# A change to a kernel

A Trainium2 kernel in raw Bass. Each change is traced through the code before it is run; then its result is given, and at the end why.

## The kernel

This version passes the check below. Parts that the changes do not touch are left out, as marked.

~~~python
from contextlib import ExitStack
import concourse.bass as bass
from concourse import mybir
ALU = mybir.AluOpType
ACT = mybir.ActivationFunctionType
AX = mybir.AxisListType
F32 = mybir.dt.float32
BF16 = mybir.dt.bfloat16
I32 = mybir.dt.int32
P = 128
DEBUG = False
def build(nc, t_in, out, dbg=None):
    N, D = t_in["x"].shape
    E = t_in["src"].shape[0]
    HID = t_in["wqkvs"].shape[1]
    LS, LT = t_in["wlr"].shape[0], t_in["wqkvs"].shape[0]
    FF = t_in["w1t"].shape[2]
    HEADS = 8
    DH = HID // HEADS
    VW = DH + 1
    KV = HID + HEADS * VW
    FC = FF // P
    T = -(-N // P)
    NP = T * P
    LAST = N - (T - 1) * P
    DUMMY = NP
    CH = 8
    CH_LOG = 3
    NB = 4
    GMAX = T + E // CH + NB
    EJ = -(-E // P)
    EL = E - (P - 1) * EJ
# ... lines 33 to 38 stand in the diff
        def sb(name, shape, dt=F32):
            return ctx.enter_context(nc.sbuf_tensor(name, shape, dt))
# ... lines 41 to 44 left out
        def dram(name, shape, dt=F32):
            return nc.dram_tensor(name, shape, dt, kind="Internal").ap()
        src_run = dram("src_run", (2 * E + CH,), I32)
# ... lines 48 to 53 left out
        ident = sb("ident", [P, P])
        upper = sb("upper", [P, P])
        iota64_i = sb("iota64_i", [P, 64], I32)
        iota64 = sb("iota64", [P, 64], BF16)
        iota8 = sb("iota8", [P, CH])
# ... lines 59 to 65 stand in the diff
        inv_cnt = sb("inv_cnt", [P, T])
        chunks_f = sb("chunks_f", [32, 4])
# ... lines 68 to 97 left out
        ids = sb("ids", [P, NB, CH], I32)
        xs = pool_a[:, 0:NB * CH * D].rearrange("p (u s d) -> p u s d", u=NB, s=CH)
        kv = pool_a[:, :].rearrange("p (u s d) -> p u s d", u=NB, s=CH)
        xp = pool_b[:, 0:T * D].rearrange("p (t d) -> p t d", d=D)
        kvn = pool_b[:, :].rearrange("p (t d) -> p t d", d=KV)
        x0 = sb("x0", [P, T, D])
# ... lines 104 to 107 left out
        wlr = sb("wlr", [P, LS, D])
        bl_bc = sb("bl_bc", [P, LS, D])
        floors = sb("floors", [P, LS])
        wi = sb("wi", [D, HID])
        wqkvs = sb("wqkvs", [P, LT, 4 * HID])
        w1 = sb("w1", [P, FF])
# ... lines 114 to 124 stand in the diff
        b1 = sb("b1", [P, FC])
        h_all = sb("h_all", [P, T, HID])
        q_all = sb("q_all", [P, T, HID])
        r_all = sb("r_all", [P, T, HID])
        y_all = sb("y_all", [P, T, D])
        q_t = sb("q_t", [P, HID])
        prod = sb("prod", [P, CH, HID])
# ... lines 132 to 165 stand in the diff
        ids_ld = [sem(f"ids_ld{u}") for u in range(NB)]
        rows_ld = [sem(f"rows_ld{u}") for u in range(NB)]
        def base(eng, t):
            return eng.value_load(meta[0:1, bass.ds(t, 1)], min_val=0, max_val=GMAX)
        def chunk_total(eng):
            return eng.value_load(meta[0:1, T:T + 1], min_val=NB, max_val=GMAX)
        def wait_count(eng, semaphore, count):
            eng.wait_ge(semaphore, count)
            eng.sem_inc(S["past_wait"], 1)
        block = ctx.enter_context(nc.Block())
        @block.sync
        def _(sp):
            sp.dma_start(src_run[0:E].rearrange("(a b) -> a b", a=625),
                         t_in["src"].rearrange("(a b) -> a b", a=625)).then_inc(S["src_ld"], 16)
            sp.dma_start(xtab[0:N, :], t_in["x"]).then_inc(S["src_ld"], 16)
            sp.wait_ge(S["dst_free"], 1)
            sp.dma_start(dst_i[0:P - 1, :], t_in["dst"][0:(P - 1) * EJ].rearrange("(p j) -> p j", j=EJ)).then_inc(S["dst_ld"], 16)
            sp.dma_start(dst_i[P - 1:P, 0:EL], t_in["dst"][(P - 1) * EJ:E].rearrange("(p j) -> p j", p=1)).then_inc(S["dst_ld"], 16)
# ... lines 184 to 192 stand in the diff
                sp.dma_start(tile[:, :, :], t_in[name].rearrange("l k n -> k l n")).then_inc(S["w_ld"], 16)
            for layer in range(LT):
                sp.dma_start(w2[:, layer, :, :], t_in["w2t"][layer].rearrange("(c k) n -> k c n", k=P)).then_inc(S["w_ld"], 16)
# ... lines 196 to 204 stand in the diff
            for i, t in enumerate((key_nat, off_nat, deg_nat)):
                sp.dma_start(natural[i, :].rearrange("(a b) -> a b", b=64), t[:, :]).then_inc(S["nat_st"], 16)
# ... lines 207 to 213 left out
            total = chunk_total(sp)
# ... lines 215 to 227 left out
            def feed(first, last):
                with sp.Fori(first, last) as layer:
# ... lines 230 to 232 left out
                    with sp.Fori(0, total, NB) as g:
                        q = layer * total + g
                        k = q // NB
                        for u in range(NB):
                            wait_count(sp, S["chunk_done"], q + (u + 1))
                            sp.dma_start(ids[:, u, :], slot_ids[bass.ds(g + u, 1), :, :].rearrange("a p s -> (a p) s")).then_inc(ids_ld[u], 16)
                            if u >= 2:
                                wait_count(sp, rows_ld[u - 2], 16 * CH * k + 16 * CH)
                                sp.sem_inc(S["gathered"], 1)
                            else:
                                with sp.If(g > 0):
                                    wait_count(sp, rows_ld[u + NB - 2], 16 * CH * k)
                                    sp.sem_inc(S["gathered"], 1)
                    kl = (layer + 1) * total // NB
                    for u in range(NB - 2, NB):
                        wait_count(sp, rows_ld[u], 16 * CH * kl)
                        sp.sem_inc(S["gathered"], 1)
            sp.sem_inc(S["chunk_done"], NB)
# ... lines 251 to 257 stand in the diff
            nc.gpsimd.iota(diff_i[:, :], pattern=[[1, P]], base=0, channel_multiplier=-1).then_inc(S["const_pool"], 1)
            nc.gpsimd.iota(iota64_i[:, :], pattern=[[1, 64]], base=0, channel_multiplier=0).then_inc(S["const_pool"], 1)
            nc.gpsimd.iota(node_i[:, :], pattern=[[P, T]], base=0, channel_multiplier=1).then_inc(S["const_pool"], 1)
            nc.gpsimd.iota(nodekey_i[:, :], pattern=[[-1, 64]], base=4095, channel_multiplier=-64).then_inc(S["const_pool"], 1)
            pool.wait_ge(S["rec_ready"], 1)
            for t in range(T):
                pool.indirect_dma_start(posrec, bass.IndirectOffsetOnAxis(ap=rank_i[:, t:t + 1], axis=0),
# ... lines 265 to 271 stand in the diff
            pool.wait_ge(S["meta_ready"], 1)
            total = chunk_total(pool)
            runs = src_run.rearrange("(n a) -> n a", a=1)
            with pool.Fori(0, total, NB) as g:
# ... lines 276 to 291 left out
            def store(table, rows, ready, stored, count):
                for t in range(T):
                    wait_count(pool, ready, count * T + (t + 1))
                    pool.indirect_dma_start(table, bass.IndirectOffsetOnAxis(ap=posn[:, t, 0:1], axis=0),
                                            rows[:, t, :], None).then_inc(stored, 16)
                wait_count(pool, stored, count * (16 * T) + 16 * T)
# ... lines 298 to 300 left out
            gather(LS - 1, xtab, xs)
            store(kvtab, kvn, S["kv_ready"], S["kv_st"], 0)
            with pool.Fori(LS, LS + LT - 1) as layer:
                gather(layer, kvtab, kv)
# ... lines 305 to 311 stand in the diff
        @block.vector
        def _(dve):
            nc.vector.memset(dst_i, -1).then_inc(S["dst_free"], 1)
            nc.vector.memset(zeros[:, :], 0.0).then_inc(S["const_dve"], 1)
            nc.vector.memset(floors[:, 0:LS - 1], 0.0)
            nc.vector.memset(floors[:, LS - 1:LS], -3.0e38)
# ... lines 318 to 410 left out
            total = chunk_total(dve)
            with dve.Fori(0, LS) as layer:
                with dve.Fori(0, T) as t:
# ... lines 414 to 428 left out
                    nc.vector.tensor_tensor(part[:, :], p_y[:, 0:D], bl_bc[:, bass.ds(layer, 1), :], ALU.add)
                    dve.drain()
                    nc.vector.tensor_scalar(xp[:, bass.ds(t, 1), :], part[:, :], floors[:, bass.ds(layer, 1)], None, ALU.max)
                    dve.drain().then_inc(S["x_ready"], 1)
            dve.drain()
            flat = x0[:, :, :].rearrange("p t d -> p (t d)")
# ... lines 435 to 444 stand in the diff
            nc.vector.reciprocal(rstd[:, :], std[:, :])
            dve.drain()
            for t in range(T):
# ... lines 448 to 591 stand in the diff
            act.sem_inc(S["ids_stored"], NB)
            with act.Fori(0, T) as t:
                act.drain()
                nc.scalar.activation(run_at[:, :], off_pos[:, bass.ds(t, 1)], ACT.Copy)
                with act.Fori(base(act, t), base(act, t + 1)) as g:
                    wait_count(act, S["ids_stored"], g + 1)
                    act.drain()
                    nc.scalar.activation(run_i[:, bass.ds(g % NB, 1), :], run_at[:, :], ACT.Copy).then_inc(S["run_ready"], 1)
                    nc.scalar.activation(run_at[:, :], run_at[:, :], ACT.Copy, bias=float(CH))
            with act.Fori(0, LS) as layer:
                with act.Fori(0, T) as t:
                    n = layer * T + t
                    wait_count(act, S["catt"], n + 1)
                    nc.scalar.copy(catT[:, :], p_t[:, 0:P]).then_inc(S["catc"], 1)
# ... lines 606 to 652 stand in the diff
            pe.wait_ge(S["const_dve"], 2)
            zb = zeros[:, 0:32].bitcast(BF16)
            pe.sem_inc(S["hot_used"], 2)
            nc.tensor.matmul(p_hist[0:64, 0:64], zb, zb, start=True, stop=False)
            with pe.Fori(0, EJ // (2 * JB)) as i:
                for u in range(2):
                    wait_count(pe, S["hot_ready"], 2 * i + (u + 1))
                    for j in range(JB):
                        mm = nc.tensor.matmul(p_hist[0:64, 0:64], hot_hi[u][:, j, :], hot_lo[u][:, j, :], start=False, stop=False)
                    mm.then_inc(S["hot_used"], 1)
# ... lines 663 to 669 left out
            nc.tensor.transpose(p_t[0:T, 0:P], deg_pos[:, :], ident[:, :]).then_inc(S["degT_done"], 1)
            pe.wait_ge(S["cnt_ready"], 1)
            nc.tensor.matmul(p_y[0:1, 0:T + 1], chunks_f[0:T, 1:2], upper[0:T, 0:T + 1], start=True, stop=True).then_inc(S["base_done"], 1)
            pe.wait_ge(S["w_ld"], W_LOADS)
            with pe.Fori(0, LS) as layer:
                with pe.Fori(0, T) as t:
                    n = layer * T + t
                    wait_count(pe, S["catp"], n + 1)
                    nc.tensor.transpose(p_t[:, 0:P], cat[:, :], ident[:, :]).then_inc(S["catt"], 1)
# ... lines 679 to 723 stand in the diff
    from concourse import mybir as mb
    from concourse.bass_utils import run_bass_kernel_spmd as run
    a = {k: np.asarray(v) for k, v in inputs.items()}
    turned = lambda w: np.swapaxes(w, -1, -2)
# ... lines 728 to 741 left out
    arrays, t_in = {}, {}
    for name, v in given.items():
        v = np.ascontiguousarray(v)
        arrays["in_" + name] = v
        t_in[name] = nc.dram_tensor("in_" + name, v.shape, mb.dt.from_np(v.dtype), kind="ExternalInput").ap()
# ... lines 747 to 751 left out
~~~

## The check

Each version is built for the chip and then run in the instruction-level simulator with its race detector on. The run must end, and the outputs must be finite and agree with the reference within bounds. A version can fail by a data race, a semaphore race, a deadlock, NaN or inf, wrong values, a read of memory that it has not written, or a refusal by the build. The simulator fills memory that was never written with NaN and refuses most reads of bytes that still belong to an earlier tile.

## Change 1, to the kernel above

~~~diff
--- before.py
+++ after.py
@@ -33,6 +33,9 @@
     JB = next(j for j in range(32, 0, -1) if EJ % (2 * j) == 0)
     DEG_CLAMP = 4095.0
     NEG = -1.0e30
+    ZW = 512
+    Z_STORES = 16 * (3 + -(-((E + CH) // ZW) // P))
+    G = next(g for g in (5, 4, 3, 2, 1) if T % g == 0)
     W_LOADS = 16 * (2 + LT + 2 + 1 + 6 + 2)
     ctx = ExitStack()
     with ctx:
@@ -59,7 +62,7 @@
         node_i = sb("node_i", [P, T], I32)
         nodekey_i = sb("nodekey_i", [64, 64], I32)
         nodekey = sb("nodekey", [64, 64])
-        zeros = sb("zeros", [P, 1024])
+        zeros = sb("zeros", [P, ZW])
         posn = sb("posn", [P, T, 4], I32)
         deg_pos = sb("deg_pos", [P, T])
         off_pos = sb("off_pos", [P, T])
@@ -114,11 +117,12 @@
         w2 = sb("w2", [P, LT, FC, HID])
         wo = sb("wo", [P, D])
         bi_bc = sb("bi_bc", [P, HID])
-        bqkvs_bc = sb("bqkvs_bc", [P, LT, 4 * HID])
+        ones_row = sb("ones_row", [1, P])
+        bqkvs_row = sb("bqkvs_row", [1, LT, 4 * HID])
+        b2_row = sb("b2_row", [1, LT, HID])
         wbeta_bc = sb("wbeta_bc", [P, LT, 3 * HID])
         lng_bc = sb("lng_bc", [P, LT, HID])
         lnb_bc = sb("lnb_bc", [P, LT, HID])
-        b2_bc = sb("b2_bc", [P, LT, HID])
         bo_bc = sb("bo_bc", [P, D])
         b1_row = sb("b1_row", [LT * FC, P])
         b1_all = sb("b1_all", [P, LT * FC])
@@ -132,34 +136,37 @@
         empty = sb("empty", [P, CH])
         score = sb("score", [P, HEADS, CH + 1])
         top = sb("top", [P, HEADS])
-        delta = sb("delta", [P, HEADS, CH + 1])
-        expo = sb("expo", [P, HEADS, CH + 1])
-        wv = sb("wv", [P, CH + 1, HEADS * VW])
-        acc = sb("acc", [P, HEADS * VW])
-        rden = sb("rden", [P, HEADS])
-        tri = sb("tri", [P, 3 * HID])
-        triw = sb("triw", [P, 3 * HID])
-        gate = sb("gate", [P, 4])
-        y = sb("y", [P, HID])
-        stats = sb("stats", [P, 6])
+        delta = sb("delta", [P, 2, HEADS, CH + 1])
+        expo = sb("expo", [P, 2, HEADS, CH + 1])
+        wv = sb("wv", [P, 2, CH + 1, HEADS * VW])
+        acc = sb("acc", [P, G, HEADS * VW])
+        rden = sb("rden", [P, G, HEADS])
+        tri = sb("tri", [P, G, 3, HID])
+        gate = sb("gate", [P, 4, G])
+        y = sb("y", [P, G, HID])
+        stats = sb("stats", [P, T, 6])
         mv = sb("mv", [P, T, 2])
         std = sb("std", [P, T])
         rstd = sb("rstd", [P, T])
-        h1 = sb("h1", [P, HID])
-        h1T = sb("h1T", [P, P])
-        gT = sb("gT", [P, FC, P])
-        hs = sb("hs", [P, HID])
-        hT = sb("hT", [P, P])
-        xs1 = sb("xs1", [P, D])
-        xT = sb("xT", [D, P])
-        tmp = sb("tmp", [P, HID])
+        h1 = sb("h1", [P, G, HID])
+        hs = sb("hs", [P, G, HID])
+        turned_work = sb("turned_work", [P, 2 * G * P + 2 * FC * P])
+        h1T = turned_work[:, 0:G * P]
+        hT = turned_work[:, G * P:2 * G * P]
+        gT = turned_work[:, 2 * G * P:].rearrange("p (u c k) -> p u c k", u=2, c=FC)
+        triw = turned_work[:, 0:G * 3 * HID].rearrange("p (i f) -> p i f", i=G)
         psum = [ps(f"psum{i}") for i in range(8)]
-        p_hist, p_t, p_y, p_q, p_f1, p_f2, p_t2 = psum[0:7]
+        p_hist, p_t, p_y = psum[0:3]
+        p_turn = psum[0:2]
+        p_wide = psum[2:4]
+        p_f2 = psum[4:6]
+        p_acc = psum[6]
+        p_t2 = psum[7]
         names = """const_pool const_dve dst_free dst_ld src_ld zero_st hot_ready hot_used hist_done
             pre_ready pre_done nat_ready nat_st nat_ld nat_ldb nat_turned rec_ready rec_st pos_ld deg_ready degT_done
             cnt_ready base_done meta_ready run_ready raw_in ids_ready ids_stored xgath xgot
             chunk_done gathered x_ready x_st w_ld w_free catp catt catc mm_done y_free
-            out_ready out_st past_wait ones_ready b1_done b1_used w1_ld kv_ready kv_st d_ready e_done z_ready z_done var_ready std_done h1_ready h1_turned h1T_ready f1_done g_done f2_done hs_ready hs_turned hT_ready proj_done x1_ready x1_turned xT_ready hi_done hi_ready gelu_done fvar_ready fstd_done dbg_s""".split()
+            out_ready out_st past_wait ones_ready b1_done b1_used w1_ld kv_ready kv_st d_ready e_done z_ready z_done var_ready std_done h1_ready h1_turned h1T_ready f1_done g_done f2_done hs_ready hs_turned hT_ready proj_done x1_ready x1_turned xT_ready hi_done hi_ready gelu_done fvar_ready fstd_done h_saved w_ready sum_done acc_saved o_done dbg_s""".split()
         S = {n: sem(n) for n in names}
         raw_ld = [sem(f"raw_ld{u}") for u in range(NB)]
         ids_st = [sem(f"ids_st{u}") for u in range(NB)]
@@ -184,9 +191,11 @@
             sp.wait_ge(S["const_dve"], 1)
             zi = zeros[:, :].bitcast(I32)
             n_tail = E + CH
-            rows = n_tail // 1024
-            sp.dma_start(src_run[E:E + rows * 1024].rearrange("(p j) -> p j", j=1024), zi[0:rows, :]).then_inc(S["zero_st"], 16)
-            sp.dma_start(src_run[E + rows * 1024:2 * E + CH].rearrange("(p j) -> p j", p=1), zi[0:1, 0:n_tail - rows * 1024]).then_inc(S["zero_st"], 16)
+            rows = n_tail // ZW
+            for r in range(0, rows, P):
+                m = min(P, rows - r)
+                sp.dma_start(src_run[E + r * ZW:E + (r + m) * ZW].rearrange("(p j) -> p j", j=ZW), zi[0:m, :]).then_inc(S["zero_st"], 16)
+            sp.dma_start(src_run[E + rows * ZW:2 * E + CH].rearrange("(p j) -> p j", p=1), zi[0:1, 0:n_tail - rows * ZW]).then_inc(S["zero_st"], 16)
             sp.dma_start(xtab[N:NP + 1, :], zeros[0:NP + 1 - N, 0:D]).then_inc(S["zero_st"], 16)
             sp.dma_start(kvtab[DUMMY:DUMMY + 1, :], zeros[0:1, 0:KV]).then_inc(S["zero_st"], 16)
             for tile, name in ((wlr, "wlr"), (wqkvs, "wqkvs")):
@@ -196,9 +205,11 @@
             for tile, name in ((wi, "wi"), (wo, "wo")):
                 sp.dma_start(tile[:, :], t_in[name]).then_inc(S["w_ld"], 16)
             sp.dma_start(b1_row[:, :], t_in["b1"].rearrange("l (c k) -> (l c) k", k=P)).then_inc(S["w_ld"], 16)
-            for tile, name in ((bl_bc, "bl"), (bqkvs_bc, "bqkvs"), (wbeta_bc, "wbeta"), (lng_bc, "lng"), (lnb_bc, "lnb"), (b2_bc, "b2")):
+            for tile, name in ((bl_bc, "bl"), (wbeta_bc, "wbeta"), (lng_bc, "lng"), (lnb_bc, "lnb")):
                 flat = t_in[name].rearrange("(a l) n -> a (l n)", a=1)
                 sp.dma_start(tile[:, :, :].rearrange("p l n -> p (l n)"), flat.partition_broadcast(P)).then_inc(S["w_ld"], 16)
+            for tile, name in ((bqkvs_row, "bqkvs"), (b2_row, "b2")):
+                sp.dma_start(tile[:, :, :], t_in[name].rearrange("(a l) n -> a l n", a=1)).then_inc(S["w_ld"], 16)
             for tile, name in ((bi_bc, "bi"), (bo_bc, "bo")):
                 sp.dma_start(tile[:, :], t_in[name].partition_broadcast(P)).then_inc(S["w_ld"], 16)
             sp.wait_ge(S["nat_ready"], 1)
@@ -251,7 +262,6 @@
             feed(0, LS)
             sp.sem_inc(S["f1_done"], 1)
             feed(LS, LS + LT)
-            sp.wait_ge(S["out_ready"], T)
             sp.wait_ge(S["out_st"], 16 * T)
         @block.gpsimd
         def _(pool):
@@ -265,7 +275,7 @@
                                         rec[:, t, :], None).then_inc(S["rec_st"], 16)
             pool.wait_ge(S["pos_ld"], 16)
             pool.wait_ge(S["src_ld"], 32)
-            pool.wait_ge(S["zero_st"], 64)
+            pool.wait_ge(S["zero_st"], Z_STORES)
             for t in range(T):
                 pool.indirect_dma_start(x0[:, t, :], None, xtab,
                                         bass.IndirectOffsetOnAxis(ap=posn[:, t, 0:1], axis=0)).then_inc(S["xgath"], 16)
@@ -305,7 +315,7 @@
                 scatter(layer, kvtab, kvn, S["kv_ready"], S["kv_st"], layer - (LS - 1))
             gather(LS + LT - 1, kvtab, kv)
             for t in range(T):
-                pool.wait_ge(S["out_ready"], t + 1)
+                pool.wait_ge(S["out_ready"], t // G + 1)
                 m = P if t < T - 1 else LAST
                 pool.indirect_dma_start(out, bass.IndirectOffsetOnAxis(ap=posn[0:m, t, 0:1], axis=0),
                                         y_all[0:m, t, :], None).then_inc(S["out_st"], 16)
@@ -435,10 +445,11 @@
             nc.vector.tensor_tensor(flat, flat, xp.rearrange("p t d -> p (t d)"), ALU.add)
             dve.drain()
             for t in range(T):
-                nc.vector.bn_stats(stats[:, :], x0[:, t, :])
-                dve.drain()
-                nc.vector.bn_aggr(mv[:, t, :], stats[:, :])
-                dve.drain()
+                nc.vector.bn_stats(stats[:, t, :], x0[:, t, :])
+            dve.drain()
+            for t in range(T):
+                nc.vector.bn_aggr(mv[:, t, :], stats[:, t, :])
+            dve.drain()
             nc.vector.tensor_scalar(std[:, :], mv[:, :, 1], 1e-5, None, ALU.add)
             dve.drain().then_inc(S["var_ready"], 1)
             dve.wait_ge(S["std_done"], 1)
@@ -448,144 +459,150 @@
                 nc.vector.tensor_scalar(x0[:, t, :], x0[:, t, :], mv[:, t, 0:1], rstd[:, t:t + 1], ALU.subtract, ALU.mult)
             dve.drain()
             nc.vector.memset(kvn[:, :, :], 1.0)
+            nc.vector.memset(ones_row[:, :], 1.0)
+            dve.drain().then_inc(S["ones_ready"], 1)
             dve.wait_ge(S["b1_done"], 1)
-            nc.vector.tensor_copy(b1_all[:, :], p_t2[:, 0:LT * FC]).then_inc(S["b1_used"], 1)
-            def project(t, layer, n):
-                def add(dst, c, src=None):
-                    bias = bqkvs_bc[:, bass.ds(layer, 1), c * HID:(c + 1) * HID]
-                    return nc.vector.tensor_tensor(dst, p_q[:, c * HID:(c + 1) * HID], bias, ALU.add)
-                wait_count(dve, S["proj_done"], n + 1)
-                add(tmp[:, :], 0)
-                add(kvn[:, bass.ds(t, 1), 0:HID], 1)
-                vals = kvn[:, bass.ds(t, 1), HID:KV].rearrange("p a (h w) -> p (a h) w", w=VW)[:, :, 0:DH]
-                nc.vector.tensor_tensor(vals, p_q[:, 2 * HID:3 * HID].rearrange("p (h w) -> p h w", w=DH),
-                                        bqkvs_bc[:, bass.ds(layer, 1), 2 * HID:3 * HID].rearrange("p a (h w) -> p (a h) w", w=DH), ALU.add)
-                add(r_all[:, bass.ds(t, 1), :], 3)
-                dve.drain()
-                nc.vector.tensor_scalar(q_all[:, bass.ds(t, 1), :], tmp[:, :], float(DH) ** -0.5, None, ALU.mult)
-                dve.drain().then_inc(S["kv_ready"], 1)
-            with dve.Fori(0, T) as t:
-                dve.drain()
-                nc.vector.tensor_copy(xs1[:, :], x0[:, bass.ds(t, 1), :]).then_inc(S["x1_ready"], 1)
-                wait_count(dve, S["hi_done"], t + 1)
-                nc.vector.tensor_tensor(y[:, :], p_y[:, 0:HID], bi_bc[:, :], ALU.add).then_inc(S["hi_ready"], 1)
-                wait_count(dve, S["gelu_done"], t + 1)
-                nc.vector.tensor_copy(h_all[:, bass.ds(t, 1), :], hs[:, :])
-                project(t, 0, t)
-            def attend(t, layer):
-                dve.drain()
-                nc.vector.tensor_copy(q_t[:, :], q_all[:, bass.ds(t, 1), :])
-                nc.vector.memset(score[:, :, CH], NEG)
-                nc.vector.memset(acc[:, :], 0.0)
-                with dve.Fori(base(dve, t), base(dve, t + 1)) as g:
-                    q = (layer + LS) * total + g
-                    ql = layer * total + g
-                    u = g % NB
-                    wait_count(dve, S["gathered"], q + 1)
+            nc.vector.tensor_copy(b1_all[:, :], p_t2[:, 0:LT * FC])
+            dve.drain().then_inc(S["b1_used"], 1)
+            with dve.Fori(0, T // G) as j:
+                nc.vector.tensor_copy(y[:, :, 0:D], x0[:, bass.ds(j * G, G), :])
+                dve.drain().then_inc(S["x1_ready"], 1)
+                wait_count(dve, S["hi_done"], j * G + G)
+                for i in range(G):
+                    nc.vector.tensor_tensor(h1[:, i, :], p_f2[i // 4][:, i % 4 * P:(i % 4 + 1) * P], bi_bc[:, :], ALU.add)
+                dve.drain().then_inc(S["hi_ready"], 1)
+                wait_count(dve, S["hs_ready"], j + 1)
+                nc.vector.tensor_copy(h_all[:, bass.ds(j * G, G), :], hs[:, :, :])
+                dve.drain().then_inc(S["h_saved"], 1)
+            def scores(g, ql, layer):
+                u = g % NB
+                wait_count(dve, S["gathered"], LS * total + ql + 1)
+                dve.drain()
+                nc.vector.tensor_tensor(prod[:, :, :], kv[:, bass.ds(u, 1), :, 0:HID].rearrange("p u s d -> p (u s) d"),
+                                        q_t[:, :].unsqueeze(1).to_broadcast((P, CH, HID)), ALU.mult)
+                nc.vector.tensor_scalar(empty[:, :], ids[:, bass.ds(u, 1), :], float(DUMMY), NEG, ALU.is_equal, ALU.mult)
+                dve.drain()
+                nc.vector.tensor_reduce(score[:, :, 0:CH].rearrange("p h s -> p s h"),
+                                        prod[:, :, :].rearrange("p s (h d) -> p s h d", d=DH), AX.X, ALU.add)
+                dve.drain()
+                nc.vector.tensor_tensor(score[:, :, 0:CH], score[:, :, 0:CH],
+                                        empty[:, :].unsqueeze(1).to_broadcast((P, HEADS, CH)), ALU.add)
+                dve.drain()
+                nc.vector.tensor_reduce(top[:, :], score[:, :, :], AX.X, ALU.max)
+                dve.drain()
+                nc.vector.tensor_tensor(delta[:, bass.ds(g % 2, 1), :, :].rearrange("p a h s -> p (a h) s"), score[:, :, :],
+                                        top[:, :].unsqueeze(2).to_broadcast((P, HEADS, CH + 1)), ALU.subtract).then_inc(S["d_ready"], 1)
+                dve.drain()
+                nc.vector.tensor_copy(score[:, :, CH], top[:, :])
+            def weigh(g, ql):
+                u, v = g % NB, g % 2
+                wait_count(dve, S["e_done"], ql + 1)
+                nc.vector.tensor_tensor(wv[:, bass.ds(v, 1), 0:CH, :].rearrange("p a s (h w) -> p (a s) h w", w=VW),
+                                        kv[:, bass.ds(u, 1), :, HID:KV].rearrange("p u s (h w) -> p (u s) h w", w=VW),
+                                        expo[:, bass.ds(v, 1), :, 0:CH].rearrange("p a h s -> p (a s) h").unsqueeze(3).to_broadcast((P, CH, HEADS, VW)),
+                                        ALU.mult).then_inc(S["chunk_done"], 1)
+                wait_count(dve, S["sum_done"], ql + 1)
+                nc.vector.tensor_tensor(wv[:, bass.ds(v, 1), CH, :].rearrange("p a (h w) -> p (a h) w", w=VW),
+                                        p_acc[:, 0:HEADS * VW].rearrange("p (h w) -> p h w", w=VW),
+                                        expo[:, bass.ds(v, 1), :, CH:CH + 1].rearrange("p a h s -> p (a h) s").to_broadcast((P, HEADS, VW)),
+                                        ALU.mult).then_inc(S["w_ready"], 1)
+            def attend(j, layer):
+                first = base(dve, j * G)
+                with dve.Fori(j * G, j * G + G) as t:
                     dve.drain()
-                    nc.vector.tensor_tensor(prod[:, :, :], kv[:, bass.ds(u, 1), :, 0:HID].rearrange("p u s d -> p (u s) d"),
-                                            q_t[:, :].unsqueeze(1).to_broadcast((P, CH, HID)), ALU.mult)
-                    nc.vector.tensor_scalar(empty[:, :], ids[:, bass.ds(u, 1), :], float(DUMMY), NEG, ALU.is_equal, ALU.mult)
-                    dve.drain()
-                    nc.vector.tensor_reduce(score[:, :, 0:CH].rearrange("p h s -> p s h"),
-                                            prod[:, :, :].rearrange("p s (h d) -> p s h d", d=DH), AX.X, ALU.add)
-                    dve.drain()
-                    nc.vector.tensor_tensor(score[:, :, 0:CH], score[:, :, 0:CH],
-                                            empty[:, :].unsqueeze(1).to_broadcast((P, HEADS, CH)), ALU.add)
-                    dve.drain()
-                    nc.vector.tensor_reduce(top[:, :], score[:, :, :], AX.X, ALU.max)
-                    dve.drain()
-                    nc.vector.tensor_tensor(delta[:, :, :], score[:, :, :],
-                                            top[:, :].unsqueeze(2).to_broadcast((P, HEADS, CH + 1)), ALU.subtract).then_inc(S["d_ready"], 1)
-                    wait_count(dve, S["e_done"], ql + 1)
-                    nc.vector.tensor_copy(score[:, :, CH], top[:, :])
-                    nc.vector.tensor_tensor(wv[:, 0:CH, :].rearrange("p s (h w) -> p s h w", w=VW),
-                                            kv[:, bass.ds(u, 1), :, HID:KV].rearrange("p u s (h w) -> p (u s) h w", w=VW),
-                                            expo[:, :, 0:CH].rearrange("p h s -> p s h").unsqueeze(3).to_broadcast((P, CH, HEADS, VW)),
-                                            ALU.mult).then_inc(S["chunk_done"], 1)
-                    nc.vector.tensor_tensor(wv[:, CH, :].rearrange("p (h w) -> p h w", w=VW),
-                                            acc[:, :].rearrange("p (h w) -> p h w", w=VW),
-                                            expo[:, :, CH:CH + 1].to_broadcast((P, HEADS, VW)), ALU.mult)
-                    dve.drain()
-                    nc.vector.tensor_reduce(acc[:, :], wv[:, :, :].rearrange("p s f -> p f s"), AX.X, ALU.add)
-                dve.drain()
-            def finish(t, layer, n):
-                accw = acc[:, :].rearrange("p (h w) -> p h w", w=VW)
-                nc.vector.tensor_scalar(rden[:, :], accw[:, :, DH], 1e-16, None, ALU.add)
-                nc.vector.tensor_copy(tri[:, HID:2 * HID], r_all[:, bass.ds(t, 1), :])
-                dve.drain()
-                nc.vector.reciprocal(rden[:, :], rden[:, :])
-                dve.drain()
-                nc.vector.tensor_tensor(tri[:, 0:HID].rearrange("p (h w) -> p h w", w=DH), accw[:, :, 0:DH],
-                                        rden[:, :].unsqueeze(2).to_broadcast((P, HEADS, DH)), ALU.mult)
-                dve.drain()
-                nc.vector.tensor_tensor(tri[:, 2 * HID:3 * HID], tri[:, 0:HID], tri[:, HID:2 * HID], ALU.subtract)
-                dve.drain()
-                nc.vector.tensor_tensor(triw[:, :], tri[:, :], wbeta_bc[:, bass.ds(layer, 1), :], ALU.mult)
-                dve.drain()
-                nc.vector.tensor_reduce(gate[:, 0:1], triw[:, :], AX.X, ALU.add)
+                    nc.vector.tensor_copy(q_t[:, :], q_all[:, bass.ds(t, 1), :])
+                    nc.vector.memset(score[:, :, CH], 2 * NEG)
+                    with dve.Fori(base(dve, t), base(dve, t + 1)) as g:
+                        ql = layer * total + g
+                        scores(g, ql, layer)
+                        with dve.If(g > first):
+                            weigh(g + (2 * NB - 1), ql - 1)
+                last = base(dve, j * G + G)
+                weigh(last + (2 * NB - 1), layer * total + last - 1)
+            def gate_and_norm(j, layer, m):
+                ts = bass.ds(j * G, G)
+                wait_count(dve, S["acc_saved"], m * G + (G + 1))
+                accw = acc[:, :, :].rearrange("p i (h w) -> p i h w", w=VW)
+                nc.vector.tensor_scalar(rden[:, :, :], accw[:, :, :, DH], 1e-16, None, ALU.add)
+                nc.vector.tensor_copy(tri[:, :, 1, :], r_all[:, ts, :])
+                dve.drain()
+                nc.vector.reciprocal(rden[:, :, :], rden[:, :, :])
+                dve.drain()
+                for i in range(G):
+                    nc.vector.tensor_tensor(tri[:, i, 0, :].rearrange("p (h w) -> p h w", w=DH), accw[:, i, :, 0:DH],
+                                            rden[:, i, :].unsqueeze(2).to_broadcast((P, HEADS, DH)), ALU.mult)
+                dve.drain()
+                nc.vector.tensor_tensor(tri[:, :, 2, :], tri[:, :, 0, :], tri[:, :, 1, :], ALU.subtract)
+                nc.vector.tensor_tensor(y[:, :, :], tri[:, :, 0, :], h_all[:, ts, :], ALU.add)
+                dve.drain()
+                nc.vector.tensor_tensor(triw[:, :, :], tri[:, :, :, :].rearrange("p i c f -> p i (c f)"),
+                                        wbeta_bc[:, bass.ds(layer, 1), :].to_broadcast((P, G, 3 * HID)), ALU.mult)
+                dve.drain()
+                nc.vector.tensor_reduce(gate[:, 0, :], triw[:, :, :], AX.X, ALU.add)
                 dve.drain().then_inc(S["z_ready"], 1)
-                wait_count(dve, S["z_done"], n + 1)
-                nc.vector.tensor_scalar(gate[:, 2:3], gate[:, 1:2], 1.0, None, ALU.add)
-                dve.drain()
-                nc.vector.reciprocal(gate[:, 2:3], gate[:, 2:3])
-                dve.drain()
-                nc.vector.tensor_scalar(gate[:, 3:4], gate[:, 2:3], -1.0, None, ALU.mult)
-                dve.drain()
-                nc.vector.scalar_tensor_tensor(out=y[:, :], in0=tri[:, 2 * HID:3 * HID], scalar=gate[:, 3:4], in1=tri[:, 0:HID],
-                                               op0=ALU.mult, op1=ALU.add)
-                dve.drain()
-                nc.vector.tensor_tensor(y[:, :], y[:, :], h_all[:, bass.ds(t, 1), :], ALU.add)
-                dve.drain()
-                norm(y, n + 1)
-                nc.vector.tensor_scalar(tmp[:, :], y[:, :], mv[:, 0, 0:1], rstd[:, 0:1], ALU.subtract, ALU.mult)
-                dve.drain()
-                nc.vector.tensor_tensor(tmp[:, :], tmp[:, :], lng_bc[:, bass.ds(layer, 1), :], ALU.mult)
-                dve.drain()
-                nc.vector.tensor_tensor(h1[:, :], tmp[:, :], lnb_bc[:, bass.ds(layer, 1), :], ALU.add)
+                wait_count(dve, S["z_done"], m + 1)
+                nc.vector.tensor_scalar(gate[:, 2, :], gate[:, 1, :], -1.0, -1.0, ALU.mult, ALU.add)
+                dve.drain()
+                nc.vector.reciprocal(gate[:, 3, :], gate[:, 2, :])
+                dve.drain()
+                for i in range(G):
+                    nc.vector.scalar_tensor_tensor(out=y[:, i, :], in0=tri[:, i, 2, :], scalar=gate[:, 3, i:i + 1], in1=y[:, i, :],
+                                                   op0=ALU.mult, op1=ALU.add)
+                dve.drain()
+                for i in range(G):
+                    nc.vector.bn_stats(stats[:, i, :], y[:, i, :])
+                dve.drain()
+                for i in range(G):
+                    nc.vector.bn_aggr(mv[:, i, :], stats[:, i, :])
+                dve.drain()
+                nc.vector.tensor_scalar(std[:, 0:G], mv[:, 0:G, 1], 1e-5, None, ALU.add)
+                dve.drain().then_inc(S["var_ready"], 1)
+                wait_count(dve, S["std_done"], m + 2)
+                nc.vector.reciprocal(rstd[:, 0:G], std[:, 0:G])
+                dve.drain()
+                for i in range(G):
+                    nc.vector.tensor_scalar(y[:, i, :], y[:, i, :], mv[:, i, 0:1], rstd[:, i:i + 1], ALU.subtract, ALU.mult)
+                dve.drain()
+                nc.vector.tensor_tensor(y[:, :, :], y[:, :, :], lng_bc[:, bass.ds(layer, 1), :].to_broadcast((P, G, HID)), ALU.mult)
+                dve.drain()
+                nc.vector.tensor_tensor(h1[:, :, :], y[:, :, :], lnb_bc[:, bass.ds(layer, 1), :].to_broadcast((P, G, HID)), ALU.add)
                 dve.drain().then_inc(S["h1_ready"], 1)
-                wait_count(dve, S["f2_done"], n + 1)
-                nc.vector.tensor_tensor(tmp[:, :], p_f2[:, 0:HID], b2_bc[:, bass.ds(layer, 1), :], ALU.add)
-                dve.drain()
-                nc.vector.tensor_tensor(hs[:, :], tmp[:, :], h1[:, :], ALU.add)
+            def new_states(j, m):
+                wait_count(dve, S["f2_done"], m * G + G)
+                for i in range(G):
+                    nc.vector.tensor_tensor(hs[:, i, :], p_f2[i // 4][:, i % 4 * P:(i % 4 + 1) * P], h1[:, i, :], ALU.add)
                 dve.drain().then_inc(S["hs_ready"], 1)
-            def norm(v, count):
-                nc.vector.bn_stats(stats[:, :], v[:, :])
-                dve.drain()
-                nc.vector.bn_aggr(mv[:, 0, :], stats[:, :])
-                dve.drain()
-                nc.vector.tensor_scalar(std[:, 0:1], mv[:, 0, 1:2], 1e-5, None, ALU.add)
-                dve.drain().then_inc(S["var_ready"], 1)
-                wait_count(dve, S["std_done"], count + 1)
-                nc.vector.reciprocal(rstd[:, 0:1], std[:, 0:1])
-                dve.drain()
-            with dve.Fori(0, LT - 1) as layer:
-                with dve.Fori(0, T) as t:
-                    n = layer * T + t
-                    attend(t, layer)
-                    finish(t, layer, n)
-                    nc.vector.tensor_copy(h_all[:, bass.ds(t, 1), :], hs[:, :])
-                    project(t, layer + 1, n + T)
-            with dve.Fori(0, T) as t:
-                n = (LT - 1) * T + t
-                attend(t, LT - 1)
-                finish(t, LT - 1, n)
-                wait_count(dve, S["proj_done"], n + T + 1)
-                nc.vector.tensor_tensor(xs1[:, :], p_q[:, 0:D], bo_bc[:, :], ALU.add)
-                dve.drain()
-                nc.vector.tensor_tensor(xs1[:, :], xs1[:, :], x0[:, bass.ds(t, 1), :], ALU.add)
-                dve.drain()
-                nc.vector.bn_stats(stats[:, :], xs1[:, :])
-                dve.drain()
-                nc.vector.bn_aggr(mv[:, 0, :], stats[:, :])
-                dve.drain()
-                nc.vector.tensor_scalar(std[:, 0:1], mv[:, 0, 1:2], 1e-5, None, ALU.add)
+                nc.vector.tensor_copy(h_all[:, bass.ds(j * G, G), :], hs[:, :, :])
+                dve.drain().then_inc(S["h_saved"], 1)
+            def output(j):
+                wait_count(dve, S["o_done"], j * G + G)
+                for i in range(G):
+                    nc.vector.tensor_tensor(y[:, i, 0:D], p_f2[i // 4][:, i % 4 * P:i % 4 * P + D], bo_bc[:, :], ALU.add)
+                dve.drain()
+                nc.vector.tensor_tensor(y[:, :, 0:D], y[:, :, 0:D], x0[:, bass.ds(j * G, G), :], ALU.add)
+                dve.drain()
+                for i in range(G):
+                    nc.vector.bn_stats(stats[:, i, :], y[:, i, 0:D])
+                dve.drain()
+                for i in range(G):
+                    nc.vector.bn_aggr(mv[:, i, :], stats[:, i, :])
+                dve.drain()
+                nc.vector.tensor_scalar(std[:, 0:G], mv[:, 0:G, 1], 1e-5, None, ALU.add)
                 dve.drain().then_inc(S["fvar_ready"], 1)
-                wait_count(dve, S["fstd_done"], t + 1)
-                nc.vector.reciprocal(rstd[:, 0:1], std[:, 0:1])
-                dve.drain()
-                nc.vector.tensor_scalar(y_all[:, bass.ds(t, 1), :], xs1[:, :], mv[:, 0, 0:1], rstd[:, 0:1], ALU.subtract, ALU.mult)
+                wait_count(dve, S["fstd_done"], j + 1)
+                nc.vector.reciprocal(rstd[:, 0:G], std[:, 0:G])
+                dve.drain()
+                for i in range(G):
+                    nc.vector.tensor_scalar(y_all[:, bass.ds(j * G + i, 1), :], y[:, i, 0:D], mv[:, i, 0:1], rstd[:, i:i + 1], ALU.subtract, ALU.mult)
                 dve.drain().then_inc(S["out_ready"], 1)
+            with dve.Fori(0, LT) as layer:
+                with dve.Fori(0, T // G) as j:
+                    m = layer * (T // G) + j
+                    attend(j, layer)
+                    gate_and_norm(j, layer, m)
+                    new_states(j, m)
+                    with dve.If(layer == LT - 1):
+                        output(j)
         @block.scalar
         def _(act):
             act.wait_ge(S["meta_ready"], 1)
@@ -606,47 +623,67 @@
             act.wait_ge(S["var_ready"], 1)
             nc.scalar.activation(std[:, :], std[:, :], ACT.Sqrt)
             act.drain().then_inc(S["std_done"], 1)
-            def copy_state(n):
-                wait_count(act, S["hs_turned"], n + 1)
-                nc.scalar.copy(hT[:, :], p_t[:, 0:P])
-                act.drain().then_inc(S["hT_ready"], 1)
-            with act.Fori(0, T) as t:
-                wait_count(act, S["x1_turned"], t + 1)
-                nc.scalar.copy(xT[:, :], p_t[0:D, 0:P]).then_inc(S["xT_ready"], 1)
-                wait_count(act, S["hi_ready"], t + 1)
-                nc.scalar.activation(hs[:, :], y[:, :], ACT.Gelu)
-                act.drain()
-                act.sem_inc(S["gelu_done"], 1)
-                act.sem_inc(S["hs_ready"], 1)
-                copy_state(t)
+            def turned(src, dst, name_in, name_out, m):
+                for i in range(G):
+                    wait_count(act, S[name_in], m * G + (i + 1))
+                    nc.scalar.copy(dst[:, i * P:(i + 1) * P], src[i % 2][:, 0:P]).then_inc(S[name_out], 1)
+            def projections(j, n0):
+                for i in range(G):
+                    wait_count(act, S["proj_done"], n0 + (i + 1))
+                    ts = bass.ds(j * G + i, 1)
+                    p = p_wide[i % 2]
+                    nc.scalar.activation(q_all[:, ts, :], p[:, 0:HID], ACT.Copy, scale=float(DH) ** -0.5)
+                    nc.scalar.activation(kvn[:, ts, 0:HID], p[:, HID:2 * HID], ACT.Copy)
+                    nc.scalar.activation(kvn[:, ts, HID:KV].rearrange("p a (h w) -> p (a h) w", w=VW)[:, :, 0:DH],
+                                         p[:, 2 * HID:3 * HID].rearrange("p (h w) -> p h w", w=DH), ACT.Copy)
+                    nc.scalar.activation(r_all[:, ts, :], p[:, 3 * HID:4 * HID], ACT.Copy)
+                    act.drain().then_inc(S["kv_ready"], 1)
+            with act.Fori(0, T // G) as j:
+                for i in range(G):
+                    wait_count(act, S["x1_turned"], j * G + (i + 1))
+                    nc.scalar.copy(h1T[0:D, i * P:(i + 1) * P], p_turn[i % 2][0:D, 0:P]).then_inc(S["xT_ready"], 1)
+                wait_count(act, S["hi_ready"], j + 1)
+                nc.scalar.activation(hs[:, :, :], h1[:, :, :], ACT.Gelu)
+                act.drain().then_inc(S["hs_ready"], 1)
+                turned(p_turn, hT, "hs_turned", "hT_ready", j)
+                projections(j, j * G)
             act.wait_ge(S["b1_used"], 1)
             total = chunk_total(act)
             with act.Fori(0, LT) as layer:
                 act.drain()
                 nc.scalar.copy(b1[:, :], b1_all[:, bass.ds(layer * FC, FC)])
-                with act.Fori(0, T) as t:
-                    n = layer * T + t
-                    with act.Fori(base(act, t), base(act, t + 1)) as g:
-                        wait_count(act, S["d_ready"], layer * total + g + 1)
-                        nc.scalar.activation(expo[:, :, :], delta[:, :, :], ACT.Exp)
-                        act.drain().then_inc(S["e_done"], 1)
-                    wait_count(act, S["z_ready"], n + 1)
-                    nc.scalar.activation(gate[:, 1:2], gate[:, 0:1], ACT.Exp, scale=-1.0)
+                with act.Fori(0, T // G) as j:
+                    m = layer * (T // G) + j
+                    for i in range(G):
+                        t = j * G + i
+                        with act.Fori(base(act, t), base(act, t + 1)) as g:
+                            wait_count(act, S["d_ready"], layer * total + g + 1)
+                            v = bass.ds(g % 2, 1)
+                            nc.scalar.activation(expo[:, v, :, :].rearrange("p a h s -> p (a h s)"),
+                                                 delta[:, v, :, :].rearrange("p a h s -> p (a h s)"), ACT.Exp)
+                            act.drain().then_inc(S["e_done"], 1)
+                        wait_count(act, S["sum_done"], layer * total + base(act, t + 1) + 1)
+                        nc.scalar.copy(acc[:, i, :], p_acc[:, 0:HEADS * VW]).then_inc(S["acc_saved"], 1)
+                    wait_count(act, S["z_ready"], m + 1)
+                    nc.scalar.activation(gate[:, 1, :], gate[:, 0, :], ACT.Exp, scale=-1.0)
                     act.drain().then_inc(S["z_done"], 1)
-                    wait_count(act, S["var_ready"], n + 2)
-                    nc.scalar.activation(std[:, 0:1], std[:, 0:1], ACT.Sqrt)
+                    wait_count(act, S["var_ready"], m + 2)
+                    nc.scalar.activation(std[:, 0:G], std[:, 0:G], ACT.Sqrt)
                     act.drain().then_inc(S["std_done"], 1)
-                    wait_count(act, S["h1_turned"], n + 1)
-                    nc.scalar.copy(h1T[:, :], p_t2[:, 0:P])
-                    act.drain().then_inc(S["h1T_ready"], 1)
-                    wait_count(act, S["f1_done"], n + 2)
-                    for c in range(FC):
-                        nc.scalar.activation(gT[:, c, :], p_f1[:, c * P:(c + 1) * P], ACT.Gelu, bias=b1[:, c:c + 1])
-                    act.drain().then_inc(S["g_done"], 1)
-                    copy_state(n + T)
-                    with act.If(layer == LT - 1):
-                        wait_count(act, S["fvar_ready"], t + 1)
-                        nc.scalar.activation(std[:, 0:1], std[:, 0:1], ACT.Sqrt)
+                    turned(p_turn, h1T, "h1_turned", "h1T_ready", m)
+                    for i in range(G):
+                        wait_count(act, S["f1_done"], m * G + (i + 2))
+                        if i >= 2:
+                            wait_count(act, S["f2_done"], m * G + (i - 1))
+                        for c in range(FC):
+                            nc.scalar.activation(gT[:, i % 2, c, :], p_wide[i % 2][:, c * P:(c + 1) * P], ACT.Gelu, bias=b1[:, c:c + 1])
+                        act.drain().then_inc(S["g_done"], 1)
+                    turned(p_turn, hT, "hs_turned", "hT_ready", m + T // G)
+                    with act.If(layer < LT - 1):
+                        projections(j, m * G + T)
+                    with act.Else():
+                        wait_count(act, S["fvar_ready"], j + 1)
+                        nc.scalar.activation(std[:, 0:G], std[:, 0:G], ACT.Sqrt)
                         act.drain().then_inc(S["fstd_done"], 1)
         @block.tensor
         def _(pe):
@@ -679,45 +716,70 @@
                     wait_count(pe, S["catc"], n + 1)
                     nc.tensor.matmul(p_y[:, 0:D], catT[:, :], wlr[:, bass.ds(layer, 1), :], start=True, stop=True).then_inc(S["mm_done"], 1)
             nc.tensor.transpose(p_t2[:, 0:LT * FC], b1_row[:, :], ident[0:LT * FC, 0:LT * FC]).then_inc(S["b1_done"], 1)
-            def state_out(layer, n):
-                wait_count(pe, S["hs_ready"], n + 1)
-                nc.tensor.transpose(p_t[:, 0:P], hs[:, :], ident[:, :]).then_inc(S["hs_turned"], 1)
-                wait_count(pe, S["hT_ready"], n + 1)
-                nc.tensor.matmul(p_q[:, :], hT[:, :], wqkvs[:, bass.ds(layer, 1), :], start=True, stop=True).then_inc(S["proj_done"], 1)
-            with pe.Fori(0, T) as t:
-                wait_count(pe, S["x1_ready"], t + 1)
-                nc.tensor.transpose(p_t[0:D, 0:P], xs1[:, :], ident[:, :]).then_inc(S["x1_turned"], 1)
-                wait_count(pe, S["xT_ready"], t + 1)
-                nc.tensor.matmul(p_y[:, 0:HID], xT[:, :], wi[:, :], start=True, stop=True).then_inc(S["hi_done"], 1)
-                state_out(0, t)
-            def feed_forward(n):
-                wait_count(pe, S["h1_ready"], n + 1)
-                nc.tensor.transpose(p_t2[:, 0:P], h1[:, :], ident[:, :]).then_inc(S["h1_turned"], 1)
-                wait_count(pe, S["h1T_ready"], n + 1)
+            pe.wait_ge(S["ones_ready"], 1)
+            pe.sem_inc(S["acc_saved"], 1)
+            nc.tensor.matmul(p_acc[:, 0:HEADS * VW], ident[:, :], zeros[:, 0:HEADS * VW], start=True, stop=True).then_inc(S["sum_done"], 1)
+            def turn(states, name_in, name_out, copied, m, rows=P):
+                wait_count(pe, S[name_in], m + 1)
+                for i in range(G):
+                    if i >= 2:
+                        wait_count(pe, S[copied], m * G + (i - 1))
+                    nc.tensor.transpose(p_turn[i % 2][0:rows, 0:P], states[:, i, 0:rows], ident[:, :]).then_inc(S[name_out], 1)
+            def project(layer, m):
+                turn(hs, "hs_ready", "hs_turned", "hT_ready", m)
+                for i in range(G):
+                    wait_count(pe, S["hT_ready"], m * G + (i + 1))
+                    if i >= 2:
+                        wait_count(pe, S["kv_ready"], m * G + (i - 1))
+                    nc.tensor.matmul(p_wide[i % 2][:, :], ones_row[:, :], bqkvs_row[:, bass.ds(layer, 1), :], start=True, stop=False)
+                    nc.tensor.matmul(p_wide[i % 2][:, :], hT[:, i * P:(i + 1) * P], wqkvs[:, bass.ds(layer, 1), :],
+                                     start=False, stop=True).then_inc(S["proj_done"], 1)
+            def column(i, width):
+                return p_f2[i // 4][:, i % 4 * P:i % 4 * P + width]
+            with pe.Fori(0, T // G) as j:
+                turn(y, "x1_ready", "x1_turned", "xT_ready", j, rows=D)
+                for i in range(G):
+                    wait_count(pe, S["xT_ready"], j * G + (i + 1))
+                    nc.tensor.matmul(column(i, HID), h1T[0:D, i * P:(i + 1) * P], wi[:, :], start=True, stop=True).then_inc(S["hi_done"], 1)
+                project(0, j)
+            def outer(i, layer, m):
+                wait_count(pe, S["g_done"], m * G + (i + 1))
+                nc.tensor.matmul(column(i, HID), ones_row[:, :], b2_row[:, bass.ds(layer, 1), :], start=True, stop=False)
                 for c in range(FC):
-                    mm = nc.tensor.matmul(p_f1[:, c * P:(c + 1) * P], w1[:, c * P:(c + 1) * P], h1T[:, :], start=True, stop=True)
-                mm.then_inc(S["f1_done"], 1)
-                wait_count(pe, S["g_done"], n + 1)
-            def feed_forward_out(layer):
-                for c in range(FC):
-                    mm = nc.tensor.matmul(p_f2[:, 0:HID], gT[:, c, :], w2[:, bass.ds(layer, 1), c, :], start=(c == 0), stop=(c == FC - 1))
+                    mm = nc.tensor.matmul(column(i, HID), gT[:, i % 2, c, :], w2[:, bass.ds(layer, 1), c, :], start=False, stop=(c == FC - 1))
                 mm.then_inc(S["f2_done"], 1)
-            with pe.Fori(0, LT - 1) as layer:
+            total = chunk_total(pe)
+            with pe.Fori(0, LT) as layer:
                 wait_count(pe, S["w1_ld"], 16 * layer + 16)
-                with pe.Fori(0, T) as t:
-                    n = layer * T + t
-                    feed_forward(n)
-                    feed_forward_out(layer)
-                    state_out(layer + 1, n + T)
-            pe.wait_ge(S["w1_ld"], 16 * LT)
-            with pe.Fori(0, T) as t:
-                n = (LT - 1) * T + t
-                feed_forward(n)
-                feed_forward_out(LT - 1)
-                wait_count(pe, S["hs_ready"], n + T + 1)
-                nc.tensor.transpose(p_t[:, 0:P], hs[:, :], ident[:, :]).then_inc(S["hs_turned"], 1)
-                wait_count(pe, S["hT_ready"], n + T + 1)
-                nc.tensor.matmul(p_q[:, 0:D], hT[:, :], wo[:, :], start=True, stop=True).then_inc(S["proj_done"], 1)
+                with pe.Fori(0, T // G) as j:
+                    m = layer * (T // G) + j
+                    with pe.Fori(j * G, j * G + G) as t:
+                        wait_count(pe, S["acc_saved"], layer * T + t + 1)
+                        with pe.Fori(base(pe, t), base(pe, t + 1)) as g:
+                            wait_count(pe, S["w_ready"], layer * total + g + 1)
+                            for s in range(CH + 1):
+                                mm = nc.tensor.matmul(p_acc[:, 0:HEADS * VW], ident[:, :], wv[:, bass.ds(g % 2, 1), s, :],
+                                                      start=(s == 0), stop=(s == CH))
+                            mm.then_inc(S["sum_done"], 1)
+                    turn(h1, "h1_ready", "h1_turned", "h1T_ready", m)
+                    for i in range(G):
+                        if i >= 2:
+                            wait_count(pe, S["g_done"], m * G + (i - 1))
+                        wait_count(pe, S["h1T_ready"], m * G + (i + 1))
+                        for c in range(FC):
+                            mm = nc.tensor.matmul(p_wide[i % 2][:, c * P:(c + 1) * P], w1[:, c * P:(c + 1) * P], h1T[:, i * P:(i + 1) * P],
+                                                  start=True, stop=True)
+                        mm.then_inc(S["f1_done"], 1)
+                        if i:
+                            outer(i - 1, layer, m)
+                    outer(G - 1, layer, m)
+                    with pe.If(layer < LT - 1):
+                        project((layer + 1).with_bounds(min_val=1, max_val=LT - 1), m + T // G)
+                    with pe.Else():
+                        turn(hs, "hs_ready", "hs_turned", "hT_ready", m + T // G)
+                        for i in range(G):
+                            wait_count(pe, S["hT_ready"], (m + T // G) * G + (i + 1))
+                            nc.tensor.matmul(column(i, D), hT[:, i * P:(i + 1) * P], wo[:, :], start=True, stop=True).then_inc(S["o_done"], 1)
 def kernel(**inputs):
     import numpy as np
     import concourse.bacc as bacc
~~~

### Trace

1. Hunks, in order.
- Constants: `ZW`, `Z_STORES`, `G` (largest of 5..1 dividing T). `zeros` narrows to 512 columns.
- `bqkvs_row`, `b2_row`, `ones_row` replace the broadcast biases.
- `delta`, `expo`, `wv` get two slots; `acc`, `tri`, `y`, `h1`, `hs` and others get G slots; `turned_work` holds `h1T`, `hT`, `gT` and, aliased over them, `triw`.
- Banks: `p_turn` 0,1; `p_wide` 2,3; `p_f2` 4,5; `p_acc` 6; `p_t2` 7. New semaphores include `h_saved w_ready sum_done acc_saved o_done`.
- SP: zero stores loop; two row loads. Pool: `Z_STORES`, `t // G + 1`.
- DVE: batched norms; attention split into `scores`/`weigh` one chunk apart. ACT: evacuates the projections and `p_acc`. PE: the weighted sum becomes matmuls into bank 6; biases become K=1 matmuls.

2. Load counts. `W_LOADS` has 2+LT+2+1+6+2; the loops give wlr and wqkvs 2, w2 LT, wi and wo 2, b1 1, four broadcasts plus two rows 6, bi and bo 2. Zero stores are ceil(rows/128) + 1 + 2, which is `Z_STORES`. The remainder E+CH-rows*512 is below 512 and fits one row of `zeros`. The printed uses of `zeros` need KV columns at most; `p_q[:, :]` against 4*HID gave HID=128, so KV=128+8*17=264.

3. Feed against the delayed `weigh`: can the ring starve? Chunk g is announced in `gathered` after SP has passed `wait_count(sp, S["chunk_done"], q + (u + 1))` for chunk g+2, so value g+3; with the initial 4, chunks 0..g-2 must be finished. DVE enters `scores(g)` after `weigh` of g-2, which ran behind `scores(g-1)`. For g=2: chunk 0 was weighed after `scores(1)`. At a group end `weigh(last + 7, ...)` clears the last chunk. The margin is exactly zero but the wait is met. g+7 modulo 4 and modulo 2 both name chunk g-1.

4. Slots. `delta[g%2]` is rewritten after `weigh(g-2)` waited `e_done`. `expo[g%2]` is rewritten after `d_ready` of g, and DVE's read in `weigh(g-2)` precedes drains in `scores(g)`. `wv[c%2]`: `weigh(c-1)` waited `sum_done >= c`, which is the zero matmul plus chunks 0..c-2, so the reader of chunk c-2 is done.

5. Does `w_ready`, attached to the second `wv` instruction, cover the first? No drain stands between. The Trainium skill calls VectorE's queue strict FIFO and says that attached updates fire on completion; it does not say outright that one instruction's completion implies the earlier one's. Both write separate slots and no RAW lies between them. This is a residual doubt, not an established fault.

6. Bank 6: can ACT's `nc.scalar.copy(acc[:, i, :], p_acc...)` for tile t collide with DVE's read in `weigh` of the first chunk of t+1? Both wait for the same `sum_done` value, base(t+1)+1, and the Trainium skill counts two reads of one bank as a collision. However, `weigh` first waits `e_done` of that chunk, and ACT issues that Exp after the copy and increments through `act.drain()`. The order is closed there. PE's next write waits `acc_saved >= layer*T+t+1` and `w_ready`. PE's own 1 precedes all ACT increments, because those need `sum_done`.

7. ACT waits for tile t's last sum before doing Exp for t+1; that sum needs `weigh` of t's last chunk, which DVE runs after `scores` of the next tile's first chunk. `scores` needs nothing from ACT. No cycle.

8. Carry of `p_acc` between tiles: `score[:, :, CH]` is 2*NEG, so delta is at most about -1e30 even when every slot is empty (top = -1e30). Exp is 0 and the old sum is wiped; the initial zero matmul keeps 0*NaN out. This rests on each tile owning a chunk; the lines building `meta` are left out.

9. `turned_work`. `triw` needs 3*G*128 columns against 2*G*128+2*FC*128, so G <= 2*FC. FC is not printed as a number; with FC of 4, 15 <= 18 slots. DVE writes `triw` after `acc_saved >= m*G+G+1`; that follows `sum_done` of matmuls behind all of PE's reads of `hT`, `h1T`, `gT` from group m-1, and matmuls finish in program order. ACT rewrites `h1T` only after `h1_turned`, which follows DVE's drained reduce.

10. Banks 0 to 5, G=5. `turn` at i=2 waits for copy 0; i=0,1 follow consumers that waited for all five copies. `p_wide` at i=0,1 in `project`: group j's last projections are read by ACT before its next `xT_ready` or `h1T_ready`, on which PE waits. f1(2) waits gelu 0. gelu(2) waits `f2_done` of outer(0), issued before f1(2). `p_f2` columns share a bank, but each group closes before the next `start=True`, which clears bits and not data; DVE reads after `f2_done` m*G+G. `o_done` matmuls follow `hs_ready`, after DVE's reads.

11. `q_t` is copied before any `gathered` wait. Who orders ACT's write of `q_all` for tile 0? DVE's `hs_ready` wait for j=1 comes after ACT's drained `projections(0, ...)`. Later tiles follow a gather that needs every kv store; in layer 1, DVE passed `z_done` of later groups. With T//G of at least 2 this holds; T is not printed. Other rewrites: `kvn` in projections follows gathers issued after `kv_st`.

12. Counts. `f1_done` has SP's 1 plus T per layer; ACT waits m*G+i+2. `kv_ready` still rises T per pass, `proj_done` m*G+T+i+1 matches `project(..., m + T // G)`. `hs_ready` gets T//G from ACT, then DVE's, which already waited for those. `out_ready` rises once per group and Pool waits t//G+1.

13. Arithmetic: `gate[2]` = -e-1, the reciprocal is -sigmoid, and y = (out-r)*(-sigmoid)+out+h, as before. The bias by K=1 matmul precedes the main one with `start=False`; q is scaled after its bias, also as before.

14. Space: a one-row tensor reserves the same bytes on all partitions, so the rows save nothing. With G=5 and FC=4, growth is near 22 KiB; the total cannot be formed. `act.Else()` and `with_bounds` are builder forms no printed passing line shows.

15. Weighing: no fault is established on the printed lines. The riskiest access is the shared read of `p_acc`, closed by `wait_count(dve, S["e_done"], ql + 1)`. Remaining risks, by order met, are a build refusal for space or control forms, then an ordering fault around `wv`. The forecast is a pass.

Verdict before the run: it passes the check (chance of passing: 66 in 100).

### Result

The version passed the check.

## Why change 1 passed

A near version failed with a data race:

~~~text
PsumBankConflict: PSUM bank conflict (core 0): DVE READ(psum4) and the earlier PE WRITE(psum4) both use PSUM bank 4, partitions 0-31, and nothing orders them: the earlier instruction is PE instruction #975 and engine DVE is only synchronized with PE instructions through #972.
Prior Instruction I-3768 :  PE Matmult out=[dt.float32@psum4_set+384:[[512, 128], [1, 128]]] in=[dt.float32@wi_set:[[128, 64], [1, 128]], dt.float32@turned_work_set+384:[[2304, 64], [1, 128]]] start_tensor_calc=True stop_tensor_calc=True tile_size=(64, 128) tile_position=(0, 0)  update:S[hi_done]++1
[cut]
~~~

From that version to this one:

~~~diff
--- before.py
+++ after.py
@@ -468,6 +468,6 @@
                 nc.vector.tensor_copy(y[:, :, 0:D], x0[:, bass.ds(j * G, G), :])
                 dve.drain().then_inc(S["x1_ready"], 1)
-                for i in range(G):
-                    wait_count(dve, S["hi_done"], j * G + (i + 1))
+                wait_count(dve, S["hi_done"], j * G + G)
+                for i in range(G):
                     nc.vector.tensor_tensor(h1[:, i, :], p_f2[i // 4][:, i % 4 * P:(i % 4 + 1) * P], bi_bc[:, :], ALU.add)
                 dve.drain().then_inc(S["hi_ready"], 1)
@@ -569,6 +569,6 @@
                 dve.drain().then_inc(S["h1_ready"], 1)
             def new_states(j, m):
-                for i in range(G):
-                    wait_count(dve, S["f2_done"], m * G + (i + 1))
+                wait_count(dve, S["f2_done"], m * G + G)
+                for i in range(G):
                     nc.vector.tensor_tensor(hs[:, i, :], p_f2[i // 4][:, i % 4 * P:(i % 4 + 1) * P], h1[:, i, :], ALU.add)
                 dve.drain().then_inc(S["hs_ready"], 1)
@@ -576,6 +576,6 @@
                 dve.drain().then_inc(S["h_saved"], 1)
             def output(j):
-                for i in range(G):
-                    wait_count(dve, S["o_done"], j * G + (i + 1))
+                wait_count(dve, S["o_done"], j * G + G)
+                for i in range(G):
                     nc.vector.tensor_tensor(y[:, i, 0:D], p_f2[i // 4][:, i % 4 * P:i % 4 * P + D], bo_bc[:, :], ALU.add)
                 dve.drain()
~~~

The place most easily broken is the sharing of `p_f2`. `column(i, width)` puts tiles i=0 to 3 side by side in bank 4 (`psum4`) and i=4 in the next bank. PE writes each column with its own matmul (for `f2_done`, its own accumulation group), and DVE reads them back. Disjoint columns give no protection: the Trainium skill says that two engines on one PSUM bank and the same 32-partition quadrant collide, reads and writes alike, whatever the address.

The line that keeps this right is `wait_count(dve, S["hi_done"], j * G + G)` before the first `tensor_tensor`. All G matmuls of the group must have completed before DVE reads any column. The waits on `f2_done` and `o_done` have the same form.

In the near version DVE waited `j * G + (i + 1)` inside the loop. The message names the i=3 matmul: output at `psum4_set+384`, input at `turned_work_set+384`, 384 being 3*128. It is PE #975, while DVE was synchronized only through #972. Likely #972 is the i=0 matmul, three increments earlier, so DVE was reading column 0. Both used bank 4, partitions 0-31.

The `f2_done` and `o_done` hunks close the same hazard; their failure was not run. PE's next writes to these banks come after DVE's reads, through `x1_ready`, `h1_ready` and `hs_ready`.

The trace in hindsight. The forecast was right. Step 10 came nearest: "DVE reads after `f2_done` m*G+G" states the whole-group wait, but neither the matching `hi_done` nor `o_done` wait is quoted, and step 15 ranks `p_acc` as riskiest instead.

Step 2 is false in "The printed uses of `zeros` need KV columns at most": `zi[0:m, :]` reads all 512 columns, against KV=264; it fits because `zi` views the whole tile.

Steps 8, 9, 11 and 14 rested on left-out lines or unprinted values. The message's row step 2304 gives G+FC=9; with G at most 5, `triw` fits. The pass settles step 14's space and control forms for the build. The checker raised nothing on step 5's doubt about `w_ready`; that settles nothing about the chip.

To carry over. When a change packs several matmul outputs into columns of one PSUM bank, check that the reading engine waits for the last write to that bank, not just for the column it reads.
